# A change to a kernel

A Trainium2 kernel in raw Bass. Each change is traced through the code before it is run; then its result is given, and at the end why.

## The inputs

The reference program's inputs, by name, type and shape:

~~~text
L0_attn_x: float32 [1, 4096, 256]
L0_attn_Wq: float32 [256, 256]
L0_attn_bq: float32 [256]
L0_attn_Wk: float32 [2, 256, 256]
L0_attn_bk: float32 [2, 256]
L0_attn_Wv: float32 [2, 256, 256]
L0_attn_bv: float32 [2, 256]
L0_attn_Wo: float32 [256, 256]
L0_attn_bo: float32 [256]
L0_attn_ln_g: float32 [256]
L0_attn_ln_b: float32 [256]
L0_ffn_gate_w: float32 [256, 8]
L0_ffn_bias: float32 [8]
L0_ffn_up_w: float32 [8, 256, 1024]
L0_ffn_up_b: float32 [8, 1024]
L0_ffn_down_w: float32 [8, 1024, 256]
L0_ffn_down_b: float32 [8, 256]
L0_ffn_sw_up: float32 [256, 1024]
L0_ffn_sb_up: float32 [1024]
L0_ffn_sw_down: float32 [1024, 256]
L0_ffn_sb_down: float32 [256]
L0_c: float32 [1, 256]
L0_wmod: float32 [256, 1536]
~~~

## The kernel

This version passes the check below. Parts that the changes do not touch are left out, as marked.

~~~python
import math
from contextlib import ExitStack
import concourse.bass as bass
from concourse import mybir
ALU = mybir.AluOpType
ACT = mybir.ActivationFunctionType
F32 = mybir.dt.float32
F32R = mybir.dt.float32r
BF16 = mybir.dt.bfloat16
U32 = mybir.dt.uint32
I32 = mybir.dt.int32
AX = mybir.AxisListType
# ... lines 13 to 20 left out
E, TOPK = 8, 2
# ... lines 22 to 26 left out
ETL = ET + 1
# ... lines 28 to 33 left out
HALF = 512
# ... lines 35 to 37 left out
        self.nc, self.at = nc, start
# ... lines 39 to 46 left out
def adaln_block(nc, x, Wq, bq, Wk, bk, Wv, bv, Wo, bo, ln_g, ln_b, gate_w, gate_b, up_w, up_b,
# ... lines 48 to 50 left out
    sem = lambda name: ctx.enter_context(nc.semaphore(name))
# ... lines 52 to 58 left out
    def wait(eng, semaphore, value):
        eng.wait_ge(semaphore, value)
        if not isinstance(value, int):
            eng.sem_inc(waited, 1)
# ... lines 63 to 101 left out
    ktab = keep("ktab", [P, ETL], I32)
    stab = keep("stab", [P, ETL], I32)
    rtab = keep("rtab", [P, ETL], I32)
    ntab = keep("ntab", [P, ETL], I32)
# ... lines 106 to 211 left out
    with ExitStack() as mem, nc.Block(no_gpsimd_drain=True) as block:
# ... lines 213 to 216 left out
        def _(sp):
# ... lines 218 to 231 left out
            for dst, src in (
# ... lines 233 to 241 left out
            ):
                sp.dma_start(dst, src).then_inc(ld_row, 16)
# ... lines 244 to 251 left out
        def _(pool):
            step = [0]
            def link(ins):
                step[0] += 1
                ins.then_inc(pool0, 1)
# ... lines 257 to 268 left out
            for k in range(CK):
                ins = nc.gpsimd.affine_select(out=eye2[:, k], in_=eye2[:, k], compare_op=ALU.not_equal, fill=1.0,
                                              base=P * k, pattern=[[-1, C]], channel_multiplier=1)
            link(ins)
# ... lines 273 to 303 left out
            nc.gpsimd.tensor_tensor(gw[:, :, 1], gw_raw[:], f32(gw[:, :, 0]), ALU.subtract)
# ... lines 305 to 333 left out
            nc.gpsimd.tensor_tensor(wo[:, 1], woA[:], f32(wo[:, 0]), ALU.subtract)
            def split(n):
                a, k, h = n // 4, n // 2 % 2, n % 2
                at = slice(h * INNER // 2, (h + 1) * INNER // 2)
                src = sraw[:, a, k, at]
                w = (su[:, :, k, at],
                     sd[:, :, k * MK // 2:(k + 1) * MK // 2].rearrange("p b m n -> p b (m n)")[:, :, at])[a]
                nc.gpsimd.tensor_copy(w[:, 0], src).then_inc(sw_hi, 1)
                pool.wait_ge(sw_hi, n + 1)
                nc.gpsimd.tensor_tensor(w[:, 1], src, f32(w[:, 0]), ALU.subtract).then_inc(sw_lo, 1)
# ... lines 344 to 652 left out
        def _(dve):
# ... lines 654 to 666 left out
            def rest(i):
                for k in range(CK):
                    dve.wait_ge(w_hi1, CK * i + k + 1)
                    nc.vector.scalar_tensor_tensor(part_of(i)[:, 1, k], wA[:, i, k], s_col[:, k:k + 1],
                                                   f32(part_of(i)[:, 0, k]), ALU.mult, ALU.subtract
# ... lines 672 to 685 left out
            def low(g, k):
                dve.wait_ge(hi1, 2 * g + k + 1)
                nc.vector.tensor_tensor(hT[:, g % 2, 1, k], psT[:, k], f32(hT[:, g % 2, 0, k]), ALU.subtract
# ... lines 689 to 697 left out
            def unit(f, t):
# ... lines 699 to 706 left out
            def body(g, more):
# ... lines 708 to 717 left out
                def link(ins):
                    n[0] += 1
                    ins.then_inc(k_inv, 1)
# ... lines 721 to 743 left out
                elif more:
                    unit(g - 1, 0)
                    evac(0)
                    unit(g - 1, 1)
                    evac(1)
                    unit(g - 1, 2)
# ... lines 750 to 753 left out
                    unit(g - 1, 3)
# ... lines 755 to 761 left out
                else:
                    evac(0)
                    unit(g - 1, 0)
                    evac(1)
                    unit(g - 1, 1)
                    evac(2)
                    reduce(0)
                    unit(g - 1, 2)
                    evac(3)
                    unit(g - 1, 3)
# ... lines 772 to 777 left out
            for t in range(TG):
                unit(NG - 1, t)
            nn = [0]
            def chain(ins):
                nn[0] += 1
                ins.then_inc(rq_ok, 1)
# ... lines 784 to 827 left out
    sc = b2("sc", [P, TOPK, TG], F32)
    inv_e = b2("inv_e", [P, TOPK, TG], F32)
    minus = b2("minus", [P, TOPK, TG], F32)
    wp = b2("wp", [P, TOPK, TG], F32)
    h2T = b2("h2T", [P, 2, 2, CK, HALF], F32R)
    sh = b2("sh", [P, TG, C], F32)
    mx = b2("mx", [P, TG, E], F32)
    ix = b2("ix", [P, TG, E], U32)
    ixf = b2("ixf", [P, TOPK, TG], F32)
    oh = b2("oh", [P, TOPK, TG, E], F32)
    ohb = b2("ohb", [P, TG, E], BF16)
    rk = b2("rk", [P, TG, E], F32)
    rk2 = b2("rk2", [P, TOPK, TG, E], F32)
    pf = b2("pf", [P, TOPK, TG], F32)
    post = b2("post", [P, 2, TOPK, TG], U32)
    sg = b2("sg", [P, TOPK, TG], F32)
    dn = b2("dn", [P, 2, TG], F32)
    wt = b2("wt", [P, TOPK, TG], F32)
    wd = b2("wd", [P, TOPK, TG, E], F32)
    io_t = b2("io_t", [P, ETL], F32)
    io_v = b2("io_v", [P, ETL - FULL], F32)
    io_k = b2("io_k", [P, E, NT // 2], F32)
    ntl = b2("ntl", [P, E], F32)
    used = b2("used", [P, E], F32)
    upto = b2("upto", [P, E, E], F32)
    tsel = b2("tsel", [P, E, E], F32)
    tend = b2("tend", [P, E], F32)
    tbeg = b2("tbeg", [P, E], F32)
    nxt = b2("nxt", [P, E], F32)
    jump = b2("jump", [P, E], F32)
    tb = Map(nc, after_q)
    gecm = tb("gecm", [P, ETL, E], F32)
    gej = tb("gej", [P, ETL, E], F32)
    tcmp = gej[:].rearrange("p j e -> p (j e)")[:, 0:E * NT // 2].rearrange("p (e t) -> p e t", e=E)
    tabf = b2("tabf", [P, 4, ETL], F32)
    pari = b2("pari", [P, ETL], I32)
    cap = b2("cap", [P, E], F32)
    dcap = b2("dcap", [P, E], F32)
    prow = b2("prow", [P, ROW], F32)
    iota_h = b2("iota_h", [P, 2], F32)
    raw = Map(nc, SRAW)
    raw_up = raw("raw_up", [P, CK, INNER], F32)
    raw_dn = raw("raw_dn", [P, MK, C], F32)
    W = CK * INNER
    slot0, slot1 = Map(nc, q_at), Map(nc, phase)
    wup = [m(f"wup{i}", [P, 2, CK, INNER], F32R) for i, m in enumerate((slot0, slot1))]
    wdn = [m(f"wdn{i}", [P, 2, MK, C], F32R) for i, m in enumerate((slot0, slot1))]
    assert b2.at <= SRAW, (b2.at, SRAW)
    tb_c, tb_d, tb_pool, tab_ok, pad_st, db_in, up_in, dn_in, w_hi, w_ok = [sem(n) for n in (
        "tb_c", "tb_d", "tb_pool", "tab_ok", "pad_st", "db_in", "up_in", "dn_in", "w_hi", "w_ok")]
    bx = Map(nc, x_at)
    gx = bx("gx", [P, 2, 2, 2 * C], F32)
    fin = bx("fin", [P, 2, 2, C], F32)
    bs = bx("bs", [P, 2, C], F32)
    sm = bx("sm", [P, 2, C], F32)
    hin = bx("hin", [P, 2, 2, C], F32)
    meta = bx("meta", [P, 2, 2, META], F32)
    assert bx.at <= x_at + NT * C * 4
    h_in = [sem(f"h_in{i}") for i in range(2)]
    m_in = [sem(f"m_in{i}") for i in range(2)]
    def entry(eng, table, j, most):
        return eng.value_load(table[0:1, bass.ds(j, 1)], min_val=0, max_val=most)
    def load_rows(sp, row, u):
        sp.dma_start(hin[:, u], hs[bass.ds(row, TR), 0:C].rearrange("(h p) c -> p h c", p=P)).then_inc(h_in[u], 16)
    def load_tails(sp, row, u):
        sp.dma_start(meta[:, u], hs[bass.ds(row, TR), C:ROW].rearrange("(h p) c -> p h c", p=P)).then_inc(m_in[u], 16)
    up_v = up_w.rearrange("e (k p) n -> e p k n", p=P)
    down_v = down_w.rearrange("e (k p) n -> e p k n", p=P)
    def weights_up(sp, e):
        sp.dma_start(raw_up[:], up_v[bass.ds(e, 1)].rearrange("a p k n -> p (a k) n")).then_inc(up_in, 16)
    def weights_dn(sp, e):
        sp.dma_start(raw_dn[:], down_v[bass.ds(e, 1)].rearrange("a p k n -> p (a k) n")).then_inc(dn_in, 16)
    def split_hi(act, n, s, which=(0, 1), halves=(0, 1)):
        for i in which:
            wait(act, (up_in, dn_in)[i], 16 * n + 16)
            src = (raw_up, raw_dn)[i][:].rearrange("p k n -> p (k n)")
            dst = (wup, wdn)[i][s][:, 0].rearrange("p k n -> p (k n)")
# ... lines 905 to 918 stand in the diff
             "rstd2", "zo_ok", "tz_mm", "tz_hi", "tz_lo", "xb_ok", "a_mm", "x_ev", "z2_ok", "h2_set", "h2_ok",
             "th_mm", "th_hi", "th_lo", "gt_row", "gt_cp", "gt_mm", "gt_ev", "mx_ok", "w_ex", "sg_ok", "rt_dve", "rt_oh", "rt_mm", "pos_ok",
             "scat", "u_mm", "u_g", "u_hi", "u_lo", "d_mm", "sh_ev", "sh_st", "x_st", "zero_st")
    (o_mm, o_ev, stat2, self2, rse2, rstd2, zo_ok, tz_mm, tz_hi,
     tz_lo, xb_ok, a_mm, x_ev, z2_ok, h2_set, h2_ok, th_mm, th_hi, th_lo, gt_row, gt_cp, gt_mm, gt_ev, mx_ok, w_ex, sg_ok, rt_dve, rt_oh,
     rt_mm, pos_ok, scat, u_mm, u_g, u_hi, u_lo, d_mm, sh_ev, sh_st, x_st, zero_st) = [sem(n) for n in names]
    def staggered(eng, body):
        body(0, 0, True, False)
        body(1, 1, True, True)
        body(2, 0, True, True)
        with eng.Fori(1, NG // 2 - 1) as i:
            body(2 * i + 1, 1, True, True)
            body(2 * i + 2, 0, True, True)
        body(NG - 1, 1, True, True)
        body(NG, 0, False, True)
    PASSES = ((0, 0), (0, 1), (1, 0))
    tn = [0]
    def link(ins):
        tn[0] += 1
        ins.then_inc(tb_d, 1)
        nc.vector.wait_ge(tb_d, tn[0])
    per_tile = lambda a: a.unsqueeze(1).broadcast_to([P, ETL, a.shape[-1]])
    psY = ctx.enter_context(nc.psum_tensor("psY", [P, 2, HALF], F32))
    with ExitStack() as mem, nc.Block(no_gpsimd_drain=True) as block:
        psU = mem.enter_context(nc.psum_tensor("psU", [P, 2, HALF], F32))
        psZ = mem.enter_context(nc.psum_tensor("psZ", [P, 2, HALF], F32))
        psO = mem.enter_context(nc.psum_tensor("psO", [P, HALF], F32))
        psM = mem.enter_context(nc.psum_tensor("psM", [P, HALF], F32))
        GATE, RANK, TOTAL = 64, 128, 160
        out_bank = (psO[:], psZ[:, 0])
        sum_bank = (psO[:], psZ[:, 1])
        @block.tensor
        def _(pe):
            def body(g, q, att_on, ffn_on):
                f, r = g - 1, 1 - q
                first = isinstance(g, int) and g == 0
                def norms(n):
                    pe.wait_ge(sq_ok, n + 1)
                    for t in range(TG):
                        for k in range(CK):
                            at = n * NQ + t * HEADS + k * (P // D)
                            mm = nc.tensor.matmul(psM[:, at:at + P // D], square_of(n)[:, k, t * P:(t + 1) * P], heads[:],
                                                  start=True, stop=True)
                    mm.then_inc(nm_mm, 1)
                def queries(n, o):
                    s = 0
                    for k in range(CK):
                        for a, b in PASSES:
                            mm = nc.tensor.matmul((psU, psY)[n - LATER][:, o], wq[:, b, k, o * P:(o + 1) * P],
                                                  hT[:, n % 2, a, k], start=(s == 0), stop=(s == 3 * CK - 1))
                            s += 1
                    mm.then_inc(q_mm, 1)
                def outs(h):
                    if not h:
                        pe.wait_ge(q_pre, g + 1)
                    if later(g, 1):
                        pe.wait_ge(th_lo, 2 * g) if h else pe.wait_ge(x_ev, 2 * g - 1)
                    for t in (2 * h, 2 * h + 1):
                        for k in range(CK):
                            at = (t % 2) * C + k * P
                            mm = nc.tensor.matmul(out_bank[h][:, at:at + P], q5[:, k, t * P:(t + 1) * P], state[:, k],
                                                  start=True, stop=True)
                    mm.then_inc(o_mm, 1)
                def turn_z(k):
                    pe.wait_ge(zo_ok, TG * g + TG)
                    if later(g, 1):
                        pe.wait_ge(th_lo, 2 * g - 1 + k)
                    for t in range(TG):
                        mm = nc.tensor.transpose(psZ[:, k, t * P:(t + 1) * P], oz[:, t, k * P:(k + 1) * P], ident[:])
                    mm.then_inc(tz_mm, 1)
                def attend(h):
                    if not h:
                        pe.wait_ge(o_ev, 2 * g + 1)
                        pe.wait_ge(tz_lo, 2 * g + 2)
                    for t in (2 * h, 2 * h + 1):
                        n = 0
                        for k in range(CK):
# ... lines 996 to 1130 left out
        def _(act):
            def body(g, q, att_on, ffn_on):
# ... lines 1133 to 1181 left out
                if att_on and not (isinstance(g, int) and g == NG - 1):
                    g2 = g + 1
                    act.wait_ge(o_mm, 2 * g2)
                    src = qT[:, :, bass.ds(HALF * g2, HALF)]
                    nc.scalar.activation(q5[:], src, ACT.Identity, bias=expo[:, 0, 0:1]).then_inc(q_pre, 1)
# ... lines 1187 to 1198 left out
        def _(dve):
            def body(g, q, att_on, ffn_on):
# ... lines 1201 to 1203 left out
                def norm_read(lo, hi):
                    dve.wait_ge(nm_mm, hi)
                    nc.vector.tensor_copy(nq[:, 0, lo * NQ:hi * NQ], psM[:, lo * NQ:hi * NQ]).then_inc(nm_ev, 1)
                    dve.wait_ge(nm_ev, 3)
                def norms_guess(lo, hi):
                    at = slice(lo * NQ, hi * NQ)
                    inverse_guess(chain, nq[:, 1, at], nq[:, 0, at], spare[lo][:, 0:(hi - lo) * NQ])
                def norms_slope(lo, hi):
                    at = slice(lo * NQ, hi * NQ)
                    inverse_slope(chain, nq[:, 1, at], nq[:, 0, at], spare[lo][:, 0:(hi - lo) * NQ])
                def norms_move(n, lo, hi):
                    at = slice(lo * NQ, hi * NQ)
                    inverse_move(chain, nq[:, 1, at], spare[lo][:, 0:(hi - lo) * NQ], n)
# ... lines 1217 to 1230 left out
                def out_norm(h):
                    dve.wait_ge(rstd2, 4 * g + h + 1)
                    for t in (2 * h, 2 * h + 1):
                        nc.vector.tensor_scalar(oz[:, t], oz[:, t], mv2[:, 0, t, 0:1], rs2[:, 0, 1, t:t + 1],
                                                ALU.subtract, ALU.mult).then_inc(zo_ok, 1)
                def low_z(k):
                    dve.wait_ge(tz_hi, 2 * g + k + 1)
                    nc.vector.tensor_tensor(zT[:, 1, k], psZ[:, k], f32(zT[:, 0, k]), ALU.subtract).then_inc(tz_lo, 1)
# ... lines 1239 to 1249 left out
                def x_mean(h):
                    if later(g, 1) and not h:
                        dve.wait_ge(h2_ok, TG * g)
                    for t in (2 * h, 2 * h + 1):
                        wait(dve, stat2, 8 * g + TG + t + 1)
                        nc.vector.scalar_tensor_tensor(z2[:, t], tile(t), mv2[:, 1, t, 0:1], scale_b[:],
                                                       ALU.subtract, ALU.mult).then_inc(z2_ok, 1)
# ... lines 1257 to 1265 left out
                def low_h(k):
                    dve.wait_ge(th_hi, 2 * g + k + 1)
                    nc.vector.tensor_tensor(h2T[:, q, 1, k], psZ[:, k], f32(h2T[:, q, 0, k]), ALU.subtract
                                            ).then_inc(th_lo, 1)
                def low_g(m):
                    if ffn_on:
                        dve.wait_ge(u_hi, MK * f + m + 1)
                        nc.vector.tensor_tensor(glo[:, m % 3], gf[:, m % 2], f32(ghi[:, m % 3]), ALU.subtract
# ... lines 1274 to 1276 left out
                def step(ins):
                    n[0] += 1
                    ins.then_inc(rt_dve, 1)
# ... lines 1280 to 1360 left out
                if not att_on:
# ... lines 1362 to 1379 left out
                    split_lo(dve, 0, 0, (0,), (0,))
                    low_g(7)
                    split_lo(dve, 0, 0, (0,), (1,))
# ... lines 1383 to 1455 left out
            def chain(ins):
                nn[0] += 1
                ins.then_inc(rq_ok, 1)
# ... lines 1459 to 1470 left out
            def table_spans():
# ... lines 1472 to 1478 left out
                link(nc.vector.tensor_tensor(dcap[:, 0:E - 1], cap[:, 1:E], cap[:, 0:E - 1], ALU.subtract))
# ... lines 1480 to 1490 left out
        def _(pool):
            def body(g, q, att_on, ffn_on):
# ... lines 1493 to 1519 left out
                def step(ins):
                    n[0] += 1
                    ins.then_inc(w_ex, 1)
# ... lines 1523 to 1558 left out
            def link(ins):
                n[0] += 1
                ins.then_inc(tb_pool, 1)
# ... lines 1562 to 1578 left out
        def _(sp):
# ... lines 1580 to 1594 left out
            e_first = entry(sp, etab, 0, E - 1)
# ... lines 1596 to 1599 left out
            first_rows = [entry(sp, rtab, j, E * REG - TR) for j in range(2)]
# ... lines 1601 to 1619 left out
             "ey_mm", "ey_ev", "y_ok", "s_ok", "b_ok", "ix_c", "ix_ok", "f_c", "f_s")
    (ht_mm, ht_hi, ht_lo, eu_mm, eu_g, eu_hi, eu_lo, ey_mm, ey_ev, y_ok, s_ok, b_ok, ix_c, ix_ok, f_c, f_s,
     ) = [sem(n) for n in names]
    g_in = [[sem(f"g_in{i}{h}") for h in range(2)] for i in range(2)]
    w_st = [sem(f"w_st{i}") for i in range(2)]
    o_st = [sem(f"o_st{i}") for i in range(2)]
    MC = MK // 2
    held = {}
    def known(eng, table, j, most):
        if not isinstance(j, int) or j < FULL:
            return entry(eng, table, j, most)
        key = (eng.engine, table.name, j)
        for old in [k for k in held if k[0] == eng.engine and k[2] < j - 2]:
            del held[old]
        if key not in held:
            held[key] = entry(eng, table, j, most)
        return held[key]
    def tiles(eng, body, last=None):
        for j in range(4):
            body(j, j % 2, True, j // 2)
        with eng.Fori(2, FULL // 2 - 1) as i:
            body(2 * i, 0, True, i)
            body(2 * i + 1, 1, True, i)
        body(FULL - 2, 0, True, FULL // 2 - 1)
        body(FULL - 1, 1, True, FULL // 2 - 1)
        with ExitStack() as nest:
            for j in range(FULL, ET):
                if last is not None:
                    with unneeded(eng, j):
                        last(j)
                nest.enter_context(needed(eng, j))
                body(j, j % 2, j + 1 < ET, j // 2)
            if last is not None:
                last(ET)
    def needed(eng, j):
        return eng.If_ne(eng.to_reg(known(eng, stab, j, 2)), 2)
    def unneeded(eng, j):
        return eng.If_eq(eng.to_reg(known(eng, stab, j, 2)), 2)
    assert ET % 2 == 1
    with ExitStack() as mem, nc.Block(no_gpsimd_drain=True) as block:
        psU = mem.enter_context(nc.psum_tensor("psUp", [P, MC, HALF], F32))
        psH = mem.enter_context(nc.psum_tensor("psH", [P, HALF], F32))
        psE = psY
        @block.sync
        def _(sp):
            def rows(j, u):
                row = entry(sp, rtab, j, E * REG - TR)
                if later(j, 2):
                    wait(sp, ht_mm, j - 1)
                load_rows(sp, row, u)
            def ahead(j):
                e = entry(sp, ntab, j, E - 1)
                k = entry(sp, ktab, j, E)
                with sp.If_ne(sp.to_reg(e), 0):
                    wait(sp, w_ok, 2 * k + 2)
                    weights_up(sp, e)
                    weights_dn(sp, e)
            def tails(j, u):
                row = entry(sp, rtab, j, E * REG - TR)
                if later(j, 2):
                    wait(sp, y_ok, 2 * j - 2)
                    wait(sp, s_ok, 2 * j - 2)
                load_tails(sp, row, u)
            def body(j, u, more, i):
                if isinstance(j, int) and j >= FULL:
                    tails(j, u)
                if more and not (isinstance(j, int) and j == 0):
                    rows(j + 2, u)
                if not isinstance(j, int) or 0 < j < FULL - 1:
                    tails(j + 1, 1 - u)
                if more:
                    ahead(j + 1)
            load_tails(sp, entry(sp, rtab, 0, E * REG - TR), 0)
            sp.wait_ge(sh_ev, 2 * NG)
            sp.dma_start(shd_v[:, TG * (NG - 1):NT, :], sh[:]).then_inc(sh_st, 16)
            rows(2, 0)
            tails(1, 1)
            sp.wait_ge(tab_ok, 3)
            e = entry(sp, ntab, 0, E - 1)
            with sp.If_ne(sp.to_reg(e), 0):
                sp.wait_ge(w_ok, 1)
                weights_up(sp, e)
                sp.wait_ge(w_ok, 2)
                weights_dn(sp, e)
            sp.wait_ge(tab_ok, 4)
            sp.dma_start(dbias[:], down_b.partition_broadcast(P)).then_inc(db_in, 16)
            tiles(sp, body)
        @block.tensor
        def _(pe):
            def turn_h(j, u, i):
                pe.wait_ge(h_in[u], 16 * i + 16)
                if later(j, 1):
                    pe.wait_ge(ht_lo, j)
                for k in range(CK):
                    for h in range(2):
                        mm = nc.tensor.transpose(psH[:, k * TR + h * P:k * TR + (h + 1) * P],
                                                 hin[:, u, h, k * P:(k + 1) * P], ident[:])
                mm.then_inc(ht_mm, 1)
            def weights_of(j):
                if isinstance(j, int) and j == 0:
                    return 0, 0
                k_exp = known(pe, ktab, j, E)
                if isinstance(j, int) and j >= FULL:
                    return known(pe, stab, j, 2), k_exp
                return k_exp % 2, k_exp
            def chosen(j, slot, s):
                return ExitStack() if isinstance(j, int) and j == 0 else pe.If_eq(pe.to_reg(slot), s)
            def up(j, u, between=None):
                slot, k_exp = weights_of(j)
                def free(m):
                    if later(j, 1):
                        pe.wait_ge(eu_g, MK * j - MK + m + 1)
                for s in ((0,) if isinstance(j, int) and j == 0 else range(2)):
                    with chosen(j, slot, s):
                        pe.wait_ge(w_ok, 2 * k_exp + 1)
                        pe.wait_ge(ht_lo, j + 1)
                        for c in range(MC):
                            free(2 * c + 1)
                            for m in (2 * c, 2 * c + 1):
                                n = 0
                                for k in range(CK):
                                    for a, b in PASSES:
                                        mm = nc.tensor.matmul(psU[:, c, (m % 2) * TR:(m % 2 + 1) * TR],
                                                              wup[s][:, a, k, m * P:(m + 1) * P], eT[:, u, b, k],
                                                              start=(n == 0), stop=(n == 5))
                                        n += 1
                            mm.then_inc(eu_mm, 1)
                            if between is not None and c == 1:
                                between()
            def down(j, u, more, i):
                slot, k_exp = weights_of(j)
                for s in ((0,) if isinstance(j, int) and j == 0 else range(2)):
                    with chosen(j, slot, s):
                        if more:
                            turn_h(j + 2, u, i + 1)
                        pe.wait_ge(w_ok, 2 * k_exp + 2)
                        if later(j, 2):
                            pe.wait_ge(ey_ev, j - 1)
                        elif j == 0:
                            pe.wait_ge(sh_ev, 2 * NG)
                        pe.wait_ge(eu_lo, MC * j + MC)
                        for h in range(2):
                            n = 0
                            for m in range(MK):
                                for a, b in PASSES:
                                    mm = nc.tensor.matmul(psE[:, u, h * C:(h + 1) * C],
                                                          (gTh, gTl)[a][:, u, m, h * P:(h + 1) * P], wdn[s][:, b, m],
                                                          start=(n == 0), stop=(n == 3 * MK - 1))
                                    n += 1
                        mm.then_inc(ey_mm, 1)
            turn_h(0, 0, 0)
            up(0, 0, lambda: turn_h(1, 1, 0))
            pe.wait_ge(tab_ok, 4)
            def body(j, u, more, i):
                soon = isinstance(j, int) and FULL - 2 <= j < ET - 2
                if soon:
                    known(pe, stab, j + 2, 2)
                if more:
                    up(j + 1, 1 - u)
                if soon:
                    known(pe, ktab, j + 2, E)
                down(j, u, more, i)
            tiles(pe, body)
        @block.scalar
        def _(act):
            def ahead(j, new, which):
                with act.If_ne(act.to_reg(new), 0):
                    k = entry(act, ktab, j, E)
                    slot = known(act, stab, j, 2)
                    if later(j, 1):
                        wait(act, ey_mm, j)
                    for s in range(2):
                        with act.If_eq(act.to_reg(slot), 1 - s):
                            split_hi(act, k + 1, s, which)
            def high(j, u):
                act.wait_ge(ht_mm, j + 1)
                nc.scalar.copy(eT[:, u, 0].rearrange("p k n -> p (k n)"), psH[:]).then_inc(ht_hi, 1)
            def chunk(j, u, e, c):
                wait(act, eu_mm, MC * j + c + 1)
                if later(j, 1) or c >= 2:
                    wait(act, eu_lo, MC * j + c - 1)
                for m in range(2):
                    nc.scalar.activation(gu[:, c % 2, m], psU[:, c, m * TR:(m + 1) * TR], ACT.Gelu,
                                         bias=ubias[:, bass.ds(e * MK + 2 * c + m, 1)]).then_inc(eu_g, 1)
                act.wait_ge(eu_g, MK * j + 2 * c + 2)
                if later(j, 2):
                    act.wait_ge(ey_mm, j - 1)
                nc.scalar.copy(gTh[:, u, 2 * c:2 * c + 2], gu[:, c % 2]).then_inc(eu_hi, 1)
            def chunks(j, u, e, turn=MC - 1):
                for c in range(MC):
                    if c == turn:
                        high(j + 1, 1 - u)
                    chunk(j, u, e, c)
            def part_out(j, u, i, e):
                wait(act, ey_ev, j + 1)
                if later(j, 2):
                    wait(act, w_st[u], 32 * i)
                for h in range(2):
                    nc.scalar.activation(ys[:, u, h], yc[:, h], ACT.Copy, scale=meta[:, u, h, bass.ds(e + 1, 1)]
                                         ).then_inc(y_ok, 1)
            def body(j, u, more, i):
                new = entry(act, ntab, j, E - 1)
                if more:
                    e1 = known(act, etab, j + 1, E - 1)
                if later(j, 1):
                    part_out(j - 1, 1 - u, i - 1 + u, known(act, etab, j - 1, E - 1))
                ahead(j, new, (0,))
                if more and isinstance(j, int) and j + 1 >= FULL:
                    with needed(act, j + 1):
                        chunks(j + 1, 1 - u, e1)
                    with unneeded(act, j + 1):
                        high(j + 2, u)
                elif more:
                    chunks(j + 1, 1 - u, e1)
                ahead(j, new, (1,))
            high(0, 0)
            split_hi(act, 0, 0, (1,))
            chunks(0, 0, entry(act, etab, 0, E - 1), 2)
            act.wait_ge(tab_ok, 4)
# ... lines 1839 to 1851 stand in the diff
                                        f32(eT[:, u, 0].rearrange("p k n -> p (k n)")), ALU.subtract).then_inc(ht_lo, 1)
            def low_g(j, u, c):
                dve.wait_ge(eu_hi, MC * j + c + 1)
                nc.vector.tensor_tensor(gTl[:, u, 2 * c:2 * c + 2], gu[:, c % 2],
                                        f32(gTh[:, u, 2 * c:2 * c + 2]), ALU.subtract).then_inc(eu_lo, 1)
            def targets(j, u, i):
                wait(dve, m_in[u], 16 * i + 16)
                if later(j, 2):
                    wait(dve, w_st[u], 32 * i)
                    wait(dve, o_st[u], 32 * i)
                tok, half, hi = [meta[:, u, :, n:n + 1].rearrange("p h a -> p (h a)") for n in (E + 1, E + 2, E + 3)]
                nc.vector.scalar_tensor_tensor(own[:], hi, nomf[:, bass.ds(j, 1)], hi, ALU.is_ge, ALU.mult).then_inc(ix_c, 1)
                wait(dve, ix_c, 2 * j + 1)
                nc.vector.scalar_tensor_tensor(sec[:], iota_h[:], rowf[:, bass.ds(j, 1)], own[:], ALU.add, ALU.is_equal
                                               ).then_inc(ix_c, 1)
                wait(dve, ix_c, 2 * j + 2)
                nc.vector.scalar_tensor_tensor(widx[:, u], sec[:], float(BIG), half, ALU.mult, ALU.add).then_inc(ix_ok, 1)
                nc.vector.scalar_tensor_tensor(oidx[:, u], sec[:], -float(BIG), tok, ALU.mult, ALU.add).then_inc(ix_ok, 1)
            def result(j, u, e):
                wait(dve, ey_mm, j + 1)
                if isinstance(j, int) and j == 0:
                    dve.wait_ge(db_in, 16)
                if later(j, 1):
                    wait(dve, y_ok, 2 * j)
                nc.vector.tensor_tensor(yc[:], psE[:, u].rearrange("p (h c) -> p h c", c=C),
                                        dbias[:, bass.ds(e, 1), :].broadcast_to([P, 2, C]), ALU.add).then_inc(ey_ev, 1)
            def total(j, u, landed, e):
                for h in range(2):
                    wait(dve, g_in[u][h], landed)
                if later(j, 1):
                    wait(dve, s_ok, 2 * j)
                nc.vector.tensor_tensor(bs[:], gx[:, u, :, C:2 * C], gx[:, u, :, 0:C], ALU.add).then_inc(b_ok, 1)
                wait(dve, ey_ev, j + 1)
                wait(dve, b_ok, j + 1)
                if later(j, 1):
                    wait(dve, f_s, 2 * j)
                for h in range(2):
                    nc.vector.scalar_tensor_tensor(sm[:, h], yc[:, h], meta[:, u, h, bass.ds(e + 1, 1)], bs[:, h],
                                                   ALU.mult, ALU.add).then_inc(s_ok, 1)
            def largest(j):
                wait(dve, s_ok, 2 * j + 2)
                nc.vector.tensor_reduce(top[:, 0], sm[:], AX.X, ALU.max, apply_absolute_value=True).then_inc(f_c, 1)
                wait(dve, f_c, 3 * j + 1)
                nc.vector.tensor_scalar(top[:, 0], top[:, 0], EPS, None, ALU.add).then_inc(f_c, 1)
                wait(dve, f_c, 3 * j + 2)
                nc.vector.reciprocal(top[:, 1], top[:, 0]).then_inc(f_c, 1)
            def gated(j, u):
                wait(dve, f_c, 3 * j + 3)
                for h in range(2):
                    nc.vector.scalar_tensor_tensor(fin[:, u, h], sm[:, h], top[:, 1, h:h + 1], gate_fb[:],
                                                   ALU.mult, ALU.mult).then_inc(f_s, 1)
            def end(j, u, more):
                if more:
                    low_g(j + 1, 1 - u, 0)
                if later(j, 1):
                    largest(j - 1)
                if more:
                    low_g(j + 1, 1 - u, 1)
                if later(j, 1):
                    gated(j - 1, 1 - u)
                if more:
                    low_g(j + 1, 1 - u, 2)
            def start(j, u, i):
                e = known(dve, etab, j - 1, E - 1)
                result(j - 1, 1 - u, e)
                total(j - 1, 1 - u, 16 * i + 16 * u, e)
            def finish(j, u, landed, h, e):
                done = 3 * j + 3 * h
                wait(dve, g_in[u][h], landed)
                if not h:
                    wait(dve, s_ok, 2 * j)
                    wait(dve, f_s, 2 * j)
                nc.vector.tensor_tensor(bs[:, h], gx[:, u, h, C:2 * C], gx[:, u, h, 0:C], ALU.add).then_inc(b_ok, 1)
                wait(dve, ey_ev, j + 1)
                wait(dve, b_ok, j + 1 + h)
                nc.vector.scalar_tensor_tensor(sm[:, h], yc[:, h], meta[:, u, h, bass.ds(e + 1, 1)], bs[:, h],
                                               ALU.mult, ALU.add).then_inc(s_ok, 1)
                wait(dve, s_ok, 2 * j + h + 1)
                nc.vector.tensor_reduce(top[:, 0, h:h + 1], sm[:, h], AX.X, ALU.max, apply_absolute_value=True
                                        ).then_inc(f_c, 1)
                wait(dve, f_c, done + 1)
                nc.vector.tensor_scalar(top[:, 0, h:h + 1], top[:, 0, h:h + 1], EPS, None, ALU.add).then_inc(f_c, 1)
                wait(dve, f_c, done + 2)
                nc.vector.reciprocal(top[:, 1, h:h + 1], top[:, 0, h:h + 1]).then_inc(f_c, 1)
                wait(dve, f_c, done + 3)
                nc.vector.scalar_tensor_tensor(fin[:, u, h], sm[:, h], top[:, 1, h:h + 1], gate_fb[:],
                                               ALU.mult, ALU.mult).then_inc(f_s, 1)
            def last(j):
                u, i = j % 2, j // 2
                e = known(dve, etab, j - 1, E - 1)
                result(j - 1, 1 - u, e)
# ... lines 1943 to 1952 stand in the diff
                        low(j + 2, u)
                        low_g(j + 1, 1 - u, MC - 1)
                    with unneeded(dve, j + 1):
                        end(j, u, False)
                        low(j + 2, u)
                else:
                    end(j, u, more)
                    if more:
                        low(j + 2, u)
                        low_g(j + 1, 1 - u, MC - 1)
# ... lines 1963 to 1969 stand in the diff
                link(nc.vector.tensor_copy(ktab[:], tabf[:, 1]))
                link(nc.vector.tensor_scalar(pari[:], ktab[:], 1, None, ALU.bitwise_and))
                link(nc.vector.tensor_copy(tabf[:, 3], pari[:]))
                link(nc.vector.scalar_tensor_tensor(tabf[:, 3], gecm[:, :, E - 1], 2.0, tabf[:, 3], ALU.mult, ALU.max))
                nc.vector.tensor_copy(stab[:], tabf[:, 3]).then_inc(tab_ok, 1)
            def table_used():
                link(nc.vector.tensor_scalar(used[:], run, 0.0, None, ALU.is_gt))
                link(nc.vector.tensor_tensor(tbeg[:], tend[:], ntl[:], ALU.subtract))
                link(nc.vector.tensor_tensor(tsel[:], tend[:].unsqueeze(2).broadcast_to([P, E, E]),
                                             tend[:].unsqueeze(1).broadcast_to([P, E, E]), ALU.is_ge))
                link(nc.vector.tensor_reduce(nxt[:], tsel[:], AX.X, ALU.add))
                link(nc.vector.scalar_tensor_tensor(nxt[:], nxt[:], float(E), nxt[:], ALU.is_lt, ALU.mult))
                link(nc.vector.tensor_tensor(nxt[:], nxt[:], used[:], ALU.mult))
            def table_next():
                table_used()
                link(nc.vector.tensor_tensor(gej[:], io_t[:].unsqueeze(2).broadcast_to([P, ETL, E]), per_tile(tbeg[:]),
                                             ALU.is_equal))
                link(nc.vector.tensor_reduce(tabf[:, 1, FULL:ETL], gej[:, FULL:ETL], AX.X, ALU.add))
                link(nc.vector.tensor_scalar(tabf[:, 1, FULL:ETL], tabf[:, 1, FULL:ETL], 1.0, 32.0, ALU.min, ALU.mult))
                link(nc.vector.tensor_tensor(vtab[:], tabf[:, 1, FULL:ETL], io_v[:], ALU.add))
                link(nc.vector.tensor_tensor(gej[:], gej[:], per_tile(nxt[:]), ALU.mult))
                link(nc.vector.tensor_reduce(tabf[:, 0], gej[:], AX.X, ALU.add))
                nc.vector.tensor_copy(ntab[:], tabf[:, 0]).then_inc(tab_ok, 1)
            dve.wait_ge(d_mm, MK * NG)
            dve.wait_ge(sh_st, 16 * (NG - 1))
            for h in range(2):
                nc.vector.scalar_tensor_tensor(sh[:, 2 * h:2 * h + 2], psE[:, h].rearrange("p (t c) -> p t c", c=C), 0.1,
                                               sbd_row[:].unsqueeze(1).broadcast_to([P, 2, C]), ALU.mult, ALU.add
                                               ).then_inc(sh_ev, 1)
            low(0, 0)
            table_next()
            table_slots()
            low_g(0, 0, 0)
            split_lo(dve, 0, 0, (1,), (0,))
            low(1, 1)
            low_g(0, 0, 1)
            split_lo(dve, 0, 0, (1,), (1,))
            low_g(0, 0, 2)
            low_g(0, 0, 3)
            dve.wait_ge(tab_ok, 4)
            tiles(dve, body, last)
        @block.gpsimd
        def _(pool):
            def gather(j, u, i):
                wait(pool, m_in[u], 16 * i + 16)
                if later(j, 2):
                    wait(pool, s_ok, 2 * j - 2)
                if isinstance(j, int) and j >= FULL:
                    wait(pool, w_st[u], 32 * i)
                    landed = pool.value_load(vtab[0:1, j - FULL:j - FULL + 1], min_val=32, max_val=16 * ETL)
                    wait(pool, w_st[1 - u], landed)
                elif later(j, 1):
                    wait(pool, w_st[1 - u], 32 * i + 32 * u)
                for h in range(2):
# ... lines 2024 to 2030 stand in the diff
                        wait(pool, g_in[u][h], 16 * i + 16)
                    for h in range(2):
# ... lines 2033 to 2038 stand in the diff
                    gather(j + 1, 1 - u, i + u)
                elif more:
                    with needed(pool, j + 1):
                        parts()
                        gather(j + 1, 1 - u, i + u)
                for h in range(2):
                    wait(pool, f_s, 2 * j + 1 + h)
# ... lines 2046 to 2051 stand in the diff
                    wait(pool, o_st[u], 32 * ((j + 1 - u) // 2))
            pool.wait_ge(sh_st, 16 * NG)
            gather(0, 0, 0)
            pool.wait_ge(tab_ok, 4)
            tiles(pool, body, last)
    ctx.close()
_INS = ["L0_attn_x", "L0_attn_Wq", "L0_attn_bq", "L0_attn_Wk", "L0_attn_bk", "L0_attn_Wv", "L0_attn_bv",
        "L0_attn_Wo", "L0_attn_bo", "L0_attn_ln_g", "L0_attn_ln_b", "L0_ffn_gate_w", "L0_ffn_bias",
        "L0_ffn_up_w", "L0_ffn_up_b", "L0_ffn_down_w", "L0_ffn_down_b", "L0_ffn_sw_up", "L0_ffn_sb_up",
        "L0_ffn_sw_down", "L0_ffn_sb_down", "L0_c", "L0_wmod"]
def kernel(**inputs):
    import numpy as _np
    import concourse.bacc as _bacc
    from concourse.bass_utils import run_bass_kernel_spmd as _run
    nc = _bacc.Bacc("TRN2", target_bir_lowering=False, num_devices=1)
    arrays, args = {}, []
    for name in _INS:
        a = _np.ascontiguousarray(inputs[name])
        arrays[f"in_{name}"] = a
        args.append(nc.dram_tensor(f"in_{name}", a.shape, F32, kind="ExternalInput").ap())
    scratch = [nc.dram_tensor("expert_in", (E * REG, ROW), F32, kind="Internal").ap(),
               nc.dram_tensor("ffn_out", (N + P, C), F32, kind="Internal").ap()]
    out = nc.dram_tensor("out", (1, N, C), F32, kind="ExternalOutput").ap()
    adaln_block(nc, *args, *scratch, out)
    r = _run(nc, [arrays], core_ids=[0])
    return r.results[0]["out"]
~~~

## The check

Each version is built for the chip and then run in the instruction-level simulator with its race detector on. The run must end, and the outputs must be finite and agree with the reference within bounds. A version can fail by a data race, a semaphore race, a deadlock, NaN or inf, wrong values, a read of memory that it has not written, or a refusal by the build. The simulator fills memory that was never written with NaN and refuses most reads of bytes that still belong to an earlier tile.

## Change 1, to the kernel above

~~~diff
--- before.py
+++ after.py
@@ -905,14 +905,15 @@
             for h in halves:
                 at = slice(h * W // 2, (h + 1) * W // 2)
                 nc.scalar.copy(dst[:, at], src[:, at]).then_inc(w_hi, 1)
-    def split_lo(dve, n, s, which=(0, 1), halves=(0, 1)):
+    def split_lo(eng, n, s, which=(0, 1), halves=(0, 1)):
         for i in which:
             src = (raw_up, raw_dn)[i][:].rearrange("p k n -> p (k n)")
             hi, lo = [(wup, wdn)[i][s][:, a].rearrange("p k n -> p (k n)") for a in range(2)]
             for h in halves:
                 at = slice(h * W // 2, (h + 1) * W // 2)
-                dve.wait_ge(w_hi, 4 * n + 2 * i + h + 1)
-                ins = nc.vector.tensor_tensor(lo[:, at], src[:, at], f32(hi[:, at]), ALU.subtract)
+                wait(eng, w_hi, 4 * n + 2 * i + h + 1)
+                unit = nc.gpsimd if eng.engine == nc.gpsimd.engine else nc.vector
+                ins = unit.tensor_tensor(lo[:, at], src[:, at], f32(hi[:, at]), ALU.subtract)
             if halves[-1] == 1:
                 ins.then_inc(w_ok, 1)
     names = ("o_mm", "o_ev", "stat2", "self2", "rse2",
@@ -1839,13 +1840,6 @@
             tiles(act, body)
         @block.vector
         def _(dve):
-            def ahead(j, new, which):
-                with dve.If_ne(dve.to_reg(new), 0):
-                    k = entry(dve, ktab, j, E)
-                    slot = known(dve, stab, j, 2)
-                    for s in range(2):
-                        with dve.If_eq(dve.to_reg(slot), 1 - s):
-                            split_lo(dve, k + 1, s, which)
             def low(j, u):
                 dve.wait_ge(ht_hi, j + 1)
                 nc.vector.tensor_tensor(eT[:, u, 1].rearrange("p k n -> p (k n)"), psH[:],
@@ -1943,10 +1937,8 @@
                 for h in range(2):
                     finish(j - 1, 1 - u, 16 * i + 16 * u, h, e)
             def body(j, u, more, i):
-                new = entry(dve, ntab, j, E - 1)
                 if later(j, 1):
                     start(j, u, i)
-                ahead(j, new, (0,))
                 if more and isinstance(j, int) and j + 1 >= FULL:
                     with needed(dve, j + 1):
                         end(j, u, True)
@@ -1963,7 +1955,6 @@
                 if isinstance(j, int) and j >= FULL:
                     known(dve, etab, j, E - 1)
                 targets(j, u, i)
-                ahead(j, new, (1,))
             def table_slots():
                 link(nc.vector.tensor_tensor(gej[:], gecm[:], per_tile(used[:]), ALU.mult))
                 link(nc.vector.tensor_reduce(tabf[:, 1], gej[:], AX.X, ALU.add))
@@ -2024,7 +2015,15 @@
                     token = bass.IndirectOffsetOnAxis(ap=meta[:, u, h, 0:1].bitcast(U32), axis=0)
                     nc.gpsimd.indirect_dma_start(out=gx[:, u, h], out_offset=None, in_=sx[:, :], in_offset=token
                                                  ).then_inc(g_in[u][h], 16)
+            def ahead(j, new, which):
+                with pool.If_ne(pool.to_reg(new), 0):
+                    k = entry(pool, ktab, j, E)
+                    slot = known(pool, stab, j, 2)
+                    for s in range(2):
+                        with pool.If_eq(pool.to_reg(slot), 1 - s):
+                            split_lo(pool, k + 1, s, which)
             def body(j, u, more, i):
+                new = entry(pool, ntab, j, E - 1)
                 def parts():
                     wait(pool, y_ok, 2 * j + 2)
                     for h in range(2):
@@ -2033,6 +2032,7 @@
                         first = bass.IndirectOffsetOnAxis(ap=widx[:, u, h:h + 1], axis=0)
                         nc.gpsimd.indirect_dma_start(out=sx_half[:, :], out_offset=first, in_=ys[:, u, h], in_offset=None,
                                                      bounds_check=2 * N - 1, oob_is_err=False).then_inc(w_st[u], 16)
+                ahead(j, new, (0,))
                 wait(pool, ix_ok, 2 * j + 2)
                 if not isinstance(j, int) or j + 1 < FULL:
                     parts()
@@ -2046,6 +2046,7 @@
                     token = bass.IndirectOffsetOnAxis(ap=oidx[:, u, h:h + 1], axis=0)
                     nc.gpsimd.indirect_dma_start(out=out[0], out_offset=token, in_=fin[:, u, h], in_offset=None,
                                                  bounds_check=N - 1, oob_is_err=False, compute_op=ALU.add).then_inc(o_st[u], 16)
+                ahead(j, new, (1,))
             def last(j):
                 for u in range(2):
                     wait(pool, w_st[u], 32 * ((j - u) // 2))
~~~

### Trace

1. The diff, in order.
- `split_lo` takes any engine. Its wait becomes `wait(eng, w_hi, 4 * n + 2 * i + h + 1)`, and the subtract goes to `nc.gpsimd` or `nc.vector`. It touches raw_up, raw_dn, wup, wdn, w_hi and w_ok, and, through `wait`, `waited` when the count is not an int.
- The Vector `ahead` is deleted, together with its ntab load and its two calls in `body`.
- Pool gains `ahead`, a load `new = entry(pool, ntab, j, E - 1)`, a call with `(0,)` before the ix_ok wait, and a call with `(1,)` after the output scatter.

2. Is the operand legal on Pool? `lo`, `src` and `hi` are slices of `wup`/`wdn` and `raw_up`/`raw_dn`, mapped with `Map`, as are the other SBUF buffers, not with `psum_tensor`. Pool cannot touch PSUM, and no operand is PSUM. The output is F32R written from a subtract of F32 and `f32(...)`, the form already issued in `nc.gpsimd.tensor_tensor(w[:, 1], src, f32(w[:, 0]), ALU.subtract)`. `eng.engine` is the attribute already used by `known`. Nothing here is refused on the printed lines.

3. Do the table reads have a writer first? Pool runs `pool.wait_ge(tab_ok, 4)` before `tiles(pool, body, last)`. The ktab, ntab and stab copies all come earlier in the Vector stream, ending with the stab copy's increment of `tab_ok`. For j >= FULL, `known(pool, stab, j, 2)` sits inside an If, so could a register be cached only on one path? `tiles` calls `needed(eng, j)` before `body(j, ...)`, so the key is already held, and only keys below j-2 are dropped. The register is valid.

4. Is `lo` overwritten while TensorE reads it? The scalar `ahead` does `wait(act, ey_mm, j)` before `split_hi`, and Pool waits for w_hi counts that follow it. With ey_mm at j, down(j-1) is finished, so the older expert in slot 1-s is no longer read. The move keeps this order through w_hi.

5. Does one increment cover both halves on Pool? `ins.then_inc(w_ok, 1)` is attached to the second half only. The Trainium skill's GPSIMD page says that an instruction completes when all eight cores are done, and that each core starts N+1 after finishing its share of N. Both halves use the same partitions per core, so completion of the second implies the first.

6. Who increments w_ok, and in what order? Expert 0 stays on Vector. The middle block does `split_lo(dve, 0, 0, (0,), (1,))`, giving w_ok 1. The last block does `split_lo(dve, 0, 0, (1,), (1,))`, intended as w_ok 2. Expert 1 is now on Pool: body(0) with k = 0 gives n = 1, whose up part is intended as w_ok 3 and whose down part as 4. Previously every one of these was on the Vector queue. What orders Pool's first increment after Vector's second?

7. Follow Pool at j = 0. It passes `sh_st >= 16*NG`, the gather's m_in wait, and tab_ok 4. The stab copy in `table_slots()` makes tab_ok 4, and Vector issues that before `low_g(0, 0, 0)` and before both down halves. So tab_ok says nothing about w_ok 2. Pool's `ahead(0, new, (0,))` then waits for w_hi 5 and 6.

8. Follow w_hi 5 back. The scalar engine does `split_hi(act, 0, 0, (1,))` (w_hi 3, 4), then `chunks(0, 0, ..., 2)`, then the tab_ok wait, then body(0) with `ahead(0, new, (0,))`. That call waits up_in 32. In `chunk`, c = 3 waits eu_lo 2, which is `low_g(0, 0, 1)`. Vector issues that just before `split_lo(dve, 0, 0, (1,), (1,))`, so it does not cover w_ok 2 either. `part_out` is skipped at j = 0, and the ey_mm wait is skipped by `later(j, 1)`.

9. Follow up_in 32. Sync does `sp.wait_ge(w_ok, 1)`, then `weights_up(sp, e)`, and only afterwards `sp.wait_ge(w_ok, 2)` and `weights_dn(sp, e)`. The second up load therefore needs only w_ok 1. TensorE does not close the gap: eu_mm for tile 0 comes from up(0), which waits w_ok 1; the w_ok 2 wait is in down(0), later.

10. So Pool's up-split increment for expert 1 and Vector's down-split increment for expert 0 are unordered. Two waits take the value 2: Sync's `sp.wait_ge(w_ok, 2)` and TensorE's `pe.wait_ge(w_ok, 2 * k_exp + 2)` with k_exp = 0. Either can be met by 1 plus Pool's increment. Sync would then reload raw_dn, and TensorE would read `wdn[0][:, 1]`, with Vector's second half still unfinished. The branch is taken when ntab[0] is nonzero, which holds when expert 0 has rows and a later used expert exists: tbeg of expert 0 is 0 and matches j = 0.

11. Are later experts ordered? For k >= 1, Sync waits w_ok 2k+2 before both loads, and all of those increments are on Pool, in order. Only the first expert is exposed.

12. Can the new Pool placement deadlock? `ahead(j, new, (1,))` follows the wait `f_s, 2*j+2`, which comes from `gated(j)` in Vector's body j+1, after `low_g(j+2, ..., 0)` and `(…, 1)`. Those need up(j+2). If tile j+2 has the same expert as tile j+1, its up weights came from Pool's `ahead(j, new, (0,))`, so it proceeds. If the expert at j+1 owns one tile only, up(j+2) needs Pool's `ahead(j+1, new, (0,))`, which stands behind the f_s wait: a cycle. It needs a single-tile expert, which depends on routing and on N; those values are in lines left out. With several tiles per expert it does not occur.

13. Is the down split late but safe in the ordinary case? down(j+1) waits w_ok 2(k+1)+2 from Pool's `(1,)` at the end of body j. f_s 2j+2 needs ey_mm j+1, that is down(j), plus chunks of j+2 from up(j+2), which TensorE issues before down(j+1). No cycle there.

14. Weighing. The w_ok ordering fault sits at the start of the tile loop and exists for any ordinary routing; a detector that follows semaphore edges would find no path from Vector's second increment to Pool's first. The same gap could show as a data race on raw_dn or wdn, but the wait met by the wrong increment comes first. The deadlock is conditional and later. The forecast is a semaphore race on w_ok.

Verdict before the run: it fails with a semaphore race (chance of passing: 7 in 100).

### Result

The version failed with a semaphore race.

~~~text
SemaphoreRace: Pool (I-16499) increments semaphore 187:w_ok from 2 to 3 and is not ordered after SP (I-6089)'s wait for it >= 2, which can be met by DVE (I-14691) (incremented it to 2) and also by this update: on hardware the wait may pass after either.
~~~

## Trying a fix

Step 10 found this fault: Pool's update of w_ok from 2 to 3 is its first for expert 1, DVE's to 2 is the second half of expert 0's down split, and SP's wait is `sp.wait_ge(w_ok, 2)`. Pool must issue its first increment only after DVE's second.

~~~diff
--- before.py
+++ after.py
@@ -2055,4 +2055,5 @@
             gather(0, 0, 0)
             pool.wait_ge(tab_ok, 4)
+            pool.wait_ge(w_ok, 2)
             tiles(pool, body, last)
     ctx.close()
~~~

Both Vector increments of w_ok now precede every Pool increment, so the waits for 1 and 2 can be met by Vector alone. The new wait needs nothing from Pool's tile loop on the printed lines: Vector reaches its second increment before `tiles`. No count or space changes. The remaining risk is step 12's cycle, which needs an expert with a single tile, and a fault hidden behind the first. Chance of passing: 77 in 100.

The patched version passed the check.

The run confirms that Pool's wait closes the ordering fault; the patched version was not run on a chip. The patch cures the fault, since Pool can now only raise `w_ok` from 2 upwards. It gives up Pool's start of `body(0)` beside Vector's down split of expert 0. Where `ntab[0]` is zero only the load and the test are held back, since Pool's next wait, for `ix_ok` 2, is met by `targets` of tile 0, which Vector issues after that split. Step 12's cycle, and the one that step 13 missed, are left as they were.

## Why change 1 failed

The deciding rule, for a wait for at least a count, is that an increment the wait did not count is safe when it is ordered after the wait, or after the increments that the wait counted. Before the change, Vector's own queue carried every `w_ok` increment in that order.

A chip could be harmed (not run): if Pool increments first, `weights_dn` may overwrite `raw_dn` while Vector still reads it.

The trace in hindsight. The forecast was right. Steps 6 to 10 decided it, above all step 9: the second up load "needs only w_ok 1".

Step 10 is false where it says TensorE "would read `wdn[0][:, 1]`, with Vector's second half still unfinished". `down(0)` also waits `eu_lo` for MC * 0 + MC = 4, and that count comes from `low_g(0, 0, 3)`, issued two Vector instructions after the split. The exposed access is Sync's reload of `raw_dn`. Step 14 repeats the slip where it names a data race on `wdn`. Step 4 names the slot wrongly: in `ahead` the older expert's slot, which is overwritten, is s, and slot 1-s holds the current expert; its conclusion about the order holds.

Step 12's cycle for a single-tile expert holds in the printed lines when another used expert follows. The patched version still has it, so the check's input likely never meets it. The step rested on left-out sizes, and the result does not settle it on other routing. Steps 12 and 13 also misplace the prefetch: `ntab` is nonzero only at an expert's first tile, so the weights of tile j+1 come from Pool's body j only if tile j is the first and only tile of its expert. In that case step 13's "No cycle there" is false when another used expert follows that of tile j+1: the scalar engine's `ahead(j + 1, new, (0,))` waits for a load that Sync starts only after Pool's down split in body j, and it stands before the chunks of tile j+2 that the `f_s` wait needs.

To carry over. When part of a semaphore's increments moves to another engine, take each wait for at least a count, find the first increment on either engine that it does not count, and trace back whether that increment is ordered after the wait or after the increments that the wait counts; one of the two is enough. Here a load that starts at count 1 left that path open, and a wait ahead of the new engine's first increment closed it.
